# A change to a kernel

A Trainium2 kernel in raw Bass. Each change is traced through the code before it is run; then its result is given, and at the end why.

## The inputs

From the reference program:

~~~python
kernel_name = 'mk_adaln_attn_ffn_d1_seqx_r8_a3d344'
~~~

The reference program's inputs, by name, type and shape:

~~~text
x: float32 [4, 256, 256]
fside_BxSxS_0: float32 [4, 256, 256]
cond_512: float32 [4, 64]
L0_cond_w: float32 [256]
L0_cond_u: float32 [256]
L0_attn_in_proj_w: float32 [256, 1160]
L0_attn_conv_weight: float32 [4, 512]
L0_attn_conv_bias: float32 [512]
L0_attn_A_log: float32 [8]
L0_attn_dt_bias: float32 [8]
L0_attn_D_param: float32 [8]
L0_attn_norm_scale: float32 [512]
L0_attn_out_proj_w: float32 [512, 256]
L0_cond2_w: float32 [256]
L0_cond2_u: float32 [256]
L0_ffn_w1: float32 [1024, 256]
L0_ffn_b1: float32 [1024]
L0_ffn_ln_g: float32 [1024]
L0_ffn_ln_b: float32 [1024]
L0_ffn_w2: float32 [256, 1024]
L0_ffn_b2: float32 [256]
~~~

## The kernel

This version passes the check below. Parts that the changes do not touch are left out, as marked.

~~~python
from contextlib import ExitStack
import numpy as np
import concourse.bass as bass
from concourse import mybir
F32 = mybir.dt.float32
BF16 = mybir.dt.bfloat16
ALU = mybir.AluOpType
ACT = mybir.ActivationFunctionType
AX_X = mybir.AxisListType.X
P = 128
ROUND = 12582912.0
EXP_CAP = 30.0
DEN_FLOOR = 1e-8
SCALE_FLOOR = 1e-5
EPS = 1e-5
# ... lines 16 to 43 stand in the diff
        def sem(name):
            return ctx.enter_context(nc.semaphore(name))
        banks = ctx.enter_context(nc.psum_tensor("banks", [P, 8, 512], F32))
        X = [banks[:, 0, :], banks[:, 1, :]]
        TB = banks[:, 2, :]
        SB = banks[:, 3, :]
        LB = [banks[:, 4, :], banks[:, 5, :]]
        LL = banks[:, 4:6, :]
        OB = [SB, TB]
        def decay_banks(b, c):
            return banks[:, 0:2, :] if b == B - 1 and c == 1 else LL
        def h_bank(i, g):
            return TB if i < 2 else X[g] if i % 2 == 0 else LB[g]
        YB = [banks[:, 6, :], banks[:, 7, :]]
        YT = [YB[1], SB]
        ident = sb("ident", [P, P])
        ones = sb("ones", [P, P])
# ... lines 61 to 70 stand in the diff
        fdec = sb("fdec", [P, B])
        fout = sb("fout", [P, B])
        rfout = sb("rfout", [P, B])
        ew = sb("ew", [P, 2 * CT])
        eew = sb("eew", [P, 2 * CT])
        decay = sb("decay", [P, 2, CT, B])
        heads = sb("heads", [P, 3, NH])
        expa = sb("expa", [P, NH])
# ... lines 79 to 86 stand in the diff
        w1T = sb("w1T", [P, CT, NI], BF16)
        w2T = sb("w2T", [P, IT, C], BF16)
# ... lines 89 to 100 stand in the diff
        Gs = sb("Gs", [P, 2, 2, CT * T])
        th = sb("th", [P, CT * T])
        RT = sb("RT", [P, 2, CT * T])
        uT = sb("uT", [P, 2, CT, T])
        R2 = sb("R2", [P, 3, TT, C])
        bce = sb("bce", [NS, 2 * T])
        bcf = sb("bcf", [NS, 2, 2 * T])
# ... lines 108 to 119 left out
        cv = sb("cv", [P, FT, T])
        vv = sb("vv", [P, 2, TT, DI])
        dv = sb("dv", [P, TT, DI])
        vs = sb("vs", [P, DI])
        zs = sb("zs", [P, 2, TT, DI])
        dec = sb("dec", [P, TT, NH, P])
        scm = sb("scm", [P, TT, P])
        st = sb("st", [NS, DI])
        yy = sb("yy", [P, TT, DI])
# ... lines 129 to 145 left out
        q1T = sb("q1T", [P, CT, B * T], BF16)
        Ef = E[:].rearrange("p b w k t -> p (b w k t)").rearrange("p (n i f) -> p n i f", n=3, i=2)
        U, G, Y = Ef[:, 0], Ef[:, 1], Ef[:, 2]
        def y_row(i):
            return Y[:, i % 3] if i % 3 < 2 else Fs[:].rearrange("p w k t -> p (w k t)")[:, 0:NI]
        TH = wn[:, 1, 0:NI]
        Q2 = wn[:, 0].rearrange("p (i f) -> p i f", i=2)
# ... lines 153 to 166 left out
        q2T = yzT[:].rearrange("p c f t -> p (c f t)").bitcast(BF16).rearrange("p (i k t) -> p i k t", i=2, k=IT)
        ot = sb("ot", [P, 2, C])
# ... lines 169 to 194 stand in the diff
        dts = sem("dts")
        dte_ok, la_ok = sem("dte_ok"), sem("la_ok")
# ... lines 197 to 212 left out
        hq_ok, q1_ok, q1_ps, q1T_ok = sem("hq_ok"), sem("q1_ok"), sem("q1_ps"), sem("q1T_ok")
# ... lines 214 to 222 left out
        LAST = B - 1
        def halves(bank):
# ... lines 225 to 263 stand in the diff
                load(out[i // TT, (i % TT) * P:(i % TT + 1) * P, :], ot[:, i % 2], out_st[i % 2])
            for i in range(2):
                sp.wait_ge(out_st[i], 16 * (NT // 2))
        @block.gpsimd
        def _(pool):
# ... lines 269 to 282 left out
            def times_v(b, w0, w1):
                pool.wait_ge(ek_ok, b + 1)
                if b >= 2:
# ... lines 286 to 292 stand in the diff
                pool.wait_ge(ev_ok, 2 * b + 2)
                pool.tensor_tensor(Fs[:, w], Fs[:, w], E[:, b % 2, 1 + w], ALU.add).then_inc(fe_ok, 1)
# ... lines 295 to 298 left out
            def second_ratio(b):
                pool.wait_ge(num_ok, b + 1)
                pool.wait_ge(recs_ok, b + 1)
                if b >= 1:
                    pool.wait_ge(r2_ps, b)
                pool.tensor_tensor(RT[:, 1], Fs[:, 1, 1], Gs[:, 1, 0], ALU.mult).then_inc(rat2_ok, 1)
            def log_decays(b, c):
# ... lines 306 to 308 left out
                pool.tensor_tensor(dec[:, c], tri[:].unsqueeze(1).broadcast_to([P, NH, P]),
                                   la[:, b % 2, c, :].unsqueeze(2).broadcast_to([P, NH, P]), ALU.mult)\
                    .then_inc(lt_ok, 1)
            def skip_term(b, c):
# ... lines 313 to 318 left out
                pool.tensor_tensor(by_head(dv[:, c]), by_head(vv[:, b % 2, c]),
                                   heads[:, 2, :].unsqueeze(2).broadcast_to([P, NH, HD]), ALU.mult).then_inc(dv_ok, 1)
# ... lines 321 to 324 left out
            def state_values(b):
# ... lines 326 to 329 left out
                pool.tensor_tensor(by_head(vs[:]), by_head(vv[:, b % 2, 0]),
                                   grow[:, 0, :].unsqueeze(2).broadcast_to([P, NH, HD]), ALU.mult).then_inc(vs_ok, 1)
            def rsqrt(mv, r, n, src, mid, done, k, scale, eps):
                pool.tensor_scalar(mv, src, scale, eps, ALU.mult, ALU.add).then_inc(mid, 1)
# ... lines 334 to 344 left out
            def quantise_h(b):
                pool.wait_ge(hq_ok, b + 1)
                pool.wait_ge(hss_ok, b + 1)
                for c in range(TT):
                    last = pool.tensor_scalar(h0[:, c], h0[:, c], hq[:, c:c + 1], ROUND, ALU.mult, ALU.add)
                last.then_inc(q1_ok, 1)
            def residual_bias(b):
                if b == 0:
                    pool.wait_ge(b2_in, 16)
                pool.wait_ge(x2_ok, b + 1)
                pool.tensor_tensor(xb2[:, TT * b:TT * b + TT, :], x2[:],
                                   b2b[:].unsqueeze(1).broadcast_to([P, TT, C]), ALU.add).then_inc(xb2_ok, 1)
# ... lines 357 to 391 left out
            for b in range(-1, B):
                now, proj, wkv = b >= 0, b + 1 <= LAST, b + 2 <= LAST
                if b >= 1:
                    norm_h(b - 1)
                if now and wkv:
# ... lines 397 to 399 left out
                if wkv:
# ... lines 401 to 404 left out
                if wkv:
# ... lines 406 to 414 left out
                if b == LAST:
                    ffn_bias(0)
# ... lines 417 to 425 stand in the diff
                    if b == -1:
                        log_decays(b + 1, 0)
# ... lines 428 to 437 left out
                if wkv:
# ... lines 439 to 441 left out
            ffn_step(3)
            for k in range(4, NT + 4):
# ... lines 444 to 459 stand in the diff
            def make_D(b):
                act.wait_ge(gs_ok, 2 * b)
                for w in range(2):
                    for ct in range(CT):
                        dst = D[:, w, 0:2 * CT * T].rearrange("p (k c t) -> p k c t", k=2, c=CT)[:, :, ct, :]
# ... lines 465 to 474 stand in the diff
                    act.wait_ge(h0_ok, b - 2)
                act.activation(R2[:, b % 3].rearrange("p a c -> p (a c)"), TB, ACT.Copy).then_inc(r2_ok, 1)
            def features(b):
# ... lines 478 to 481 left out
                act.activation(bce[:], X[0][0:NS, :], ACT.Exp).then_inc(bce_ok, 1)
# ... lines 483 to 486 left out
                act.activation(bcf[:, b % 2], X[0][0:NS, :], ACT.Identity, bias=1.0).then_inc(bcx_ok, 1)
                act.wait_ge(sm_ps, b + 1)
                act.activation(bte[:], X[1][:, TT * NH:TT * NH + NS], ACT.Exp).then_inc(bte_ok, 1)
                act.activation(sm[:, b % 2, 0:TT * NH], X[1][:, 0:TT * NH], ACT.Copy)
                act.activation(sm[:, b % 2, TT * NH:], X[1][:, TT * NH:TT * NH + NS], ACT.Identity, bias=1.0)\
                    .then_inc(sm_ok, 1)
            def conv_last_tap(b, i):
# ... lines 494 to 506 stand in the diff
                act.activation(dty[:], dta[:], ACT.Exp).then_inc(dte_ok, 1)
            def silu_z(b, c):
# ... lines 509 to 512 left out
            def silu_conv(b, c):
# ... lines 514 to 518 left out
                act.activation(vv[:, b % 2, c], X[c], ACT.Silu).then_inc(vv_ok, 1)
            def growths(b):
# ... lines 521 to 524 left out
                act.activation(grow[:].rearrange("p a h -> p (a h)"), SB[:, TT * P:TT * P + 2 * NH], ACT.Exp)\
# ... lines 526 to 531 left out
            def state(b):
# ... lines 533 to 535 left out
                act.activation(st[:], YB[0][0:NS, :], ACT.Copy).then_inc(st_ok, 1)
            def square_y(b, c):
# ... lines 538 to 542 left out
                act.activation(junk[:, c * DI:(c + 1) * DI], YT[c], ACT.Square,
                               accum_out=yss[:, c:c + 1]).then_inc(yss_ok, 1)
            def turned_y(b, c):
# ... lines 546 to 548 left out
                act.activation(yzT[:, c].rearrange("p a t -> p (a t)"), YT[c], ACT.Copy).then_inc(yzT_ok, 1)
            def gate_h(b):
# ... lines 551 to 553 left out
                act.activation(h0[:], x2[:], ACT.Tanh, scale=0.5).then_inc(hth_ok, 1)
            def square_h(b):
# ... lines 556 to 559 left out
                for c in range(TT):
                    last = act.activation(junk[:, c * C:(c + 1) * C], h0[:, c], ACT.Square, accum_out=hss[:, c:c + 1])
                last.then_inc(hss_ok, 1)
# ... lines 563 to 570 stand in the diff
            act.wait_ge(dve_cst, 2)
# ... lines 572 to 578 stand in the diff
            act.wait_ge(w2_in, 16)
# ... lines 580 to 599 stand in the diff
                    act.wait_ge(S_ok, i)
                act.activation(TH, U[:, i % 2], ACT.Tanh, scale=0.5).then_inc(TH_ok, 1)
            def ffn_gelu(i):
# ... lines 603 to 605 left out
                act.activation(G[:, i % 2], U[:, i % 2], ACT.Gelu, scale=0.5, accum_out=gsum[:, i:i + 1])\
                    .then_inc(G_ok, 1)
            def ffn_var(i):
# ... lines 609 to 611 left out
                act.activation(junk2[:], G[:, i % 2], ACT.Square, bias=nmu[:, i:i + 1], accum_out=gvar[:, i:i + 1])\
                    .then_inc(gvar_ok, 1)
            def ffn_scale(i):
                act.wait_ge(Wg_ok, i + 1)
                act.wait_ge(grs_ok, i + 1)
                act.activation(y_row(i), y_row(i), ACT.Copy, scale=grs[:, i:i + 1]).then_inc(Yr_ok, 1)
# ... lines 618 to 621 left out
            def ffn_turned(i, g):
# ... lines 623 to 625 left out
                act.activation(q2T[:, i % 2, 4 * g:4 * g + 4, :].rearrange("p a t -> p (a t)"), YB[g],
                               ACT.Identity, bias=-ROUND).then_inc(q2T_ok, 1)
# ... lines 628 to 648 left out
            for b in range(-1, B):
                now, proj, wkv = b >= 0, b + 1 <= LAST, b + 2 <= LAST
# ... lines 651 to 675 left out
                if b >= 1:
                    turned_q1(b - 1)
# ... lines 678 to 685 stand in the diff
                    ffn_tanh(2)
                if b == LAST - 1:
# ... lines 688 to 692 left out
                    turned_y(b, 1)
                if b == LAST:
# ... lines 695 to 701 stand in the diff
                    growths(b + 1)
                    decays(b + 1, 0)
# ... lines 704 to 719 left out
        def _(dve):
            dve.memset(mhalf[:], -0.5)
            dve.memset(ones[:], 1.0)
            dve.memset(D[:, :, 2 * CT * T:], 0.0)
# ... lines 724 to 741 stand in the diff
            def flat(ap):
                return ap.rearrange("p k t -> p (k t)")
            def scans(b, w):
                e = flat(E[:, b % 2, 0])
                if w == 0:
                    dve.wait_ge(ev_ok, 2 * b + 1)
# ... lines 748 to 778 left out
            def ratio(b):
                dve.wait_ge(recs_ok, b + 1)
                if b >= 1:
                    dve.wait_ge(u_ok, b)
                dve.scalar_tensor_tensor(RT[:, 0], Fs[:, 0, 1], fout[:, b:b + 1], Gs[:, 0, 0], ALU.mult,
                                         ALU.mult).then_inc(rat_ok, 1)
            def gated(b):
                dve.wait_ge(th_ok, b + 1)
                dve.wait_ge(rat_ok, b + 1)
                if b >= 2:
# ... lines 789 to 795 stand in the diff
            dve.tensor_scalar(fdec[:], ctanh[:], 0.25, 0.75, ALU.mult, ALU.add).then_inc(dve_cst, 1)
            dve.wait_ge(ew_ok, 2)
            dve.wait_ge(dve_cst, 3)
            for w in range(2):
                for ct in range(CT):
                    last = dve.tensor_scalar(decay[:, w, ct, :], fdec[:], eew[:, w * CT + ct:w * CT + ct + 1], None,
                                             ALU.mult)
            last.then_inc(dec_ok, 1)
            dve.wait_ge(dec_ok, 1)
            dve.wait_ge(mask_ok, 1)
            for w in range(2):
                for ct in range(CT):
                    dst = D[:, w, 0:L].rearrange("p (k c t) -> p k c t", k=2, c=CT)[:, :, ct, :]
                    last = dve.tensor_scalar(dst, starts[:], decay[:, w, ct, 0:1], None, ALU.mult)
            last.then_inc(D_ok, 1)
            scans(0, 0)
            dve.reciprocal(rfout[:], fout[:])
            scans(0, 1)
# ... lines 814 to 821 stand in the diff
                .then_inc(wmean_ok, 1)
            dve.wait_ge(wmean_ok, 1)
            dve.reciprocal(wrec[:], wmean[:]).then_inc(wmean_ok, 1)
# ... lines 825 to 829 left out
            def clip_weights(i):
                dve.wait_ge(wrnd_ok, i + 1)
                dve.tensor_scalar(wn[:, i], wn[:, i], ROUND + 1.0, ROUND - 1.0, ALU.min, ALU.max).then_inc(wclip_ok, 1)
# ... lines 833 to 841 left out
            def conv_taps(b, i):
                dve.wait_ge(cv0_ok, 2 * b + i + 1)
                for n in range(2 * PAD):
                    back, j = n // 2 + 1, n % 2
                    ft = 2 * i + j
# ... lines 847 to 853 stand in the diff
                bias = heads[:, 1, :].unsqueeze(1).broadcast_to([P, TT, NH])
                logit = sm[:, b % 2, 0:TT * NH].rearrange("p (a h) -> p a h", a=TT)
# ... lines 856 to 862 stand in the diff
                        dve.wait_ge(dts, DT_STEPS * b + k)
                    if k == 2:
# ... lines 865 to 867 left out
                    if k == 0:
                        ins = dve.tensor_tensor(dtx[:], logit, bias, ALU.add)
# ... lines 870 to 893 left out
            def mask_scores(b):
                dve.wait_ge(sc_ps, b + 1)
                dve.wait_ge(grow_ok, b + 1)
                dve.tensor_tensor(scm[:], SB[:, 0:TT * P].rearrange("p (c s) -> p c s", c=TT),
                                  tri[:].unsqueeze(1).broadcast_to([P, TT, P]), ALU.mult).then_inc(scm_ok, 1)
            def attend(b, c):
                dve.wait_ge(scm_ok, b + 1)
                dve.wait_ge(dex_ok, TT * b + c + 1)
                dve.tensor_tensor(dec[:, c], dec[:, c], scm[:, c].unsqueeze(1).broadcast_to([P, NH, P]), ALU.mult)\
                    .then_inc(att_ok, 1)
            def y_scale(b):
# ... lines 905 to 907 left out
                dve.tensor_tensor(by_head(yy[:, 1]), by_head(YB[0]), grow[:, 1, :].unsqueeze(2).broadcast_to(
                    [P, NH, HD]), ALU.mult).then_inc(ty_ok, 1)
            def norm_gate(b, c):
# ... lines 911 to 916 left out
                dve.scalar_tensor_tensor(yy[:, c], YT[c], yr[:, c:c + 1], zs[:, b % 2, c],
                                         ALU.mult, ALU.mult)\
# ... lines 919 to 924 stand in the diff
                dve.tensor_tensor(x2[:], halves(YB[0]), xn[:, b], ALU.add).then_inc(x2_ok, 1)
            def ffn_in(b):
                dve.wait_ge(hth_ok, b + 1)
                dve.wait_ge(r2_ok, b + 1)
# ... lines 929 to 957 left out
            def ffn_mean(i):
                dve.wait_ge(G_ok, i + 1)
                dve.tensor_scalar(nmu[:, i:i + 1], gsum[:, i:i + 1], -1.0 / NI, None, ALU.mult).then_inc(nmu_ok, 1)
# ... lines 961 to 995 left out
            def ffn_out(i):
                dve.wait_ge(fo_ps, i + 1)
                dve.wait_ge(xb2_ok, B)
# ... lines 999 to 1024 left out
            for b in range(-1, B):
                now, proj, wkv = b >= 0, b + 1 <= LAST, b + 2 <= LAST
# ... lines 1027 to 1082 left out
                if wkv:
# ... lines 1084 to 1091 left out
                if wkv:
# ... lines 1093 to 1104 left out
        def _(pe):
            def turn(dst, src, n=P):
                return pe.transpose(dst, src, ident[0:n, 0:n])
            def mm(dst, lhsT, rhs, start, stop):
                return pe.matmul(dst, lhsT, rhs, start=start, stop=stop)
            def turn_4(dst, srcs):
# ... lines 1111 to 1134 stand in the diff
                    .then_inc(q1_ps, 1)
            def features(b):
                u = uT[:, b % 2]
                pe.wait_ge(u_ok, b + 1)
                if b >= 1:
                    pe.wait_ge(vv_ok, TT * b)
                for i, f in enumerate((B0, C0)):
                    for k in range(CT):
                        last = mm(X[0][0:NS, i * T:(i + 1) * T], inw[:, k, f:f + NS], u[:, k, :], k == 0, k == CT - 1)
                last.then_inc(bc_ps, 1)
                for c in range(TT):
                    for k in range(CT):
                        mm(X[1][:, c * NH:(c + 1) * NH], u[:, k, c * P:(c + 1) * P], inw[:, k, DT0:DT0 + NH], k == 0,
                           k == CT - 1)
                for k in range(CT):
                    last = mm(X[1][:, TT * NH:TT * NH + NS], u[:, k, 0:P], inw[:, k, B0:B0 + NS], k == 0, k == CT - 1)
                last.then_inc(sm_ps, 1)
            def conv_in(b):
                for i in range(2):
# ... lines 1154 to 1159 left out
                    for j in range(2):
                        for k in range(CT):
                            f = X0 + (2 * i + j) * P
                            last = mm(X[i][:, j * T:(j + 1) * T], inw[:, k, f:f + P], uT[:, b % 2, k, :], k == 0,
                                      k == CT - 1)
                    last.then_inc(xp_ps, 1)
            def gate_in(b):
                for c in range(TT):
                    if b >= 1:
                        pe.wait_ge(dex_ok, TT * b)
                    for k in range(CT):
                        last = mm(LB[c], uT[:, b % 2, k, c * P:(c + 1) * P], inw[:, k, Z0:Z0 + DI], k == 0,
                                  k == CT - 1)
                    last.then_inc(z_ps, 1)
            def conv_turns(b):
                pe.wait_ge(tap_ok, 4 * PAD * (b + 1))
                for c in range(TT):
                    turn_4(X[c], [cv[:, ft, c * P:(c + 1) * P] for ft in range(FT)]).then_inc(cvT_ps, 1)
            def scores(b):
                pe.wait_ge(bcf_ok, b + 1)
# ... lines 1180 to 1187 stand in the diff
                mm(SB[:, TT * P:TT * P + NH], late[:], la[:, b % 2, 0, :], True, True)
                mm(SB[:, TT * P + NH:TT * P + 2 * NH], tri[:], la[:, b % 2, 1, :], True, True).then_inc(sc_ps, 1)
            def log_decays(b, c):
# ... lines 1191 to 1197 left out
                for g in range(NH // HG):
                    heads_g = dec[:, c, g * HG:(g + 1) * HG, :].rearrange("p h s -> p (h s)")
                    last = mm(decay_banks(b, c)[:, g], late[:], heads_g, True, True)
                last.then_inc(ll_ps, 1)
            def within(b, c):
                dst = YT[c]
# ... lines 1204 to 1212 left out
                if c == 0:
                    mm(dst, ident[:], dv[:, 0], True, False)
                for h in range(NH):
                    last = mm(dst[:, h * HD:(h + 1) * HD], dec[:, c, h, :], vv[:, b % 2, c, h * HD:(h + 1) * HD],
                              c == 1 and h == 0, c == 0 and h == NH - 1)
                if c == 1:
                    pe.wait_ge(skip_ok, b + 1)
                    last = mm(dst, ident[:], yy[:, 1], False, True)
                last.then_inc(y_ps, 1)
            def state(b):
# ... lines 1223 to 1226 left out
                mm(YB[0][0:NS, :], sm[:, b % 2, TT * NH:], vs[:], True, True).then_inc(st_ps, 1)
            def between(b):
                pe.wait_ge(st_ok, b + 1)
                mm(YB[0], bcf[:, b % 2, T + P:T + 2 * P], st[:], True, True).then_inc(yi_ps, 1)
            def y_turns(b, c):
                pe.wait_ge(yz_ok, TT * b + c + 1)
                turn_4(YT[c], [yy[:, c, ft * P:(ft + 1) * P] for ft in range(FT)]).then_inc(yzT_ps, 1)
            def project(b):
# ... lines 1235 to 1237 left out
                for c in range(TT):
                    pe.wait_ge(yzT_ok, TT * b + c + 1)
                    for ft in range(FT):
                        last = mm(YB[0][:, c * C:(c + 1) * C], yzT[:, c, ft, :], outw[:, ft, :], ft == 0,
# ... lines 1242 to 1278 stand in the diff
                        pe.wait_ge(q1T_ok, i + 1)
                elif i < 4:
                    pe.wait_ge(dex_ok, TT * B)
                else:
                    pe.wait_ge(U_ok, 2 * (i - 1))
                for k in range(CT):
                    last = mm(h_bank(i, g), q1T[:, k, i * P:(i + 1) * P], w1T[:, k, g * 512:(g + 1) * 512], k == 0,
                              k == CT - 1)
                last.then_inc(h_ps, 1)
            def ffn_turns(i):
                pe.wait_ge(Q2_ok, i + 1)
                for g in range(2):
                    if i >= 1:
                        pe.wait_ge(q2T_ok, 2 * (i - 1) + g + 1)
                    else:
                        pe.wait_ge(x2_ok, B)
                    turn_4(YB[g], [Q2[:, i % 2, (4 * g + k) * P:(4 * g + k + 1) * P] for k in range(4)])\
                        .then_inc(q2_ps, 1)
            def ffn_down(i):
                if i >= 2:
                    pe.wait_ge(ot_ok, i - 1)
                for k in range(IT):
                    if k % 4 == 0:
                        pe.wait_ge(q2T_ok, 2 * i + k // 4 + 1)
                    last = mm(OB[i % 2][:, 0:C], q2T[:, i % 2, k, :], w2T[:, k, :], k == 0, k == IT - 1)
                last.then_inc(fo_ps, 1)
# ... lines 1305 to 1315 left out
            for b in range(-1, B):
                now, proj, wkv = b >= 0, b + 1 <= LAST, b + 2 <= LAST
# ... lines 1318 to 1339 left out
                    y_turns(b, 0)
                if b >= 1:
# ... lines 1342 to 1358 stand in the diff
                    y_turns(b, 1)
                if b == LAST - 1:
# ... lines 1361 to 1369 stand in the diff
                    log_decays(b + 1, 1)
            ffn_step(2)
            ffn_step(3)
# ... lines 1373 to 1389 stand in the diff
    args.append(nc.dram_tensor("out_0_dram", shape, F32, kind="ExternalOutput").ap())
    build(nc, *args)
    r = run_bass_kernel_spmd(nc, [arrays], core_ids=[0])
    return r.results[0]["out_0_dram"]
~~~

## The check

Each version is built for the chip and then run in the instruction-level simulator with its race detector on. The run must end, and the outputs must be finite and agree with the reference within bounds. A version can fail by a data race, a semaphore race, a deadlock, NaN or inf, wrong values, a read of memory that it has not written, or a refusal by the build. The simulator fills memory that was never written with NaN and refuses most reads of bytes that still belong to an earlier tile.

## Change 1, to the kernel above

~~~diff
--- before.py
+++ after.py
@@ -16,28 +16,28 @@
 RMS_EPS = 1e-6
 QMAX = 127.0
 ATANH = [1.0 / (2 * k + 1) for k in range(1, 8)]
-def build(nc, x, fside, cond, wkv1_w, wkv1_u, in_w, conv_w, conv_b, a_log, dt_bias, d_param, norm_scale,
-          out_w, wkv2_w, wkv2_u, w1, b1, ln_g, ln_b, w2, b2, out):
+def build(nc, x, xT, kT, cond, prm, hprm, in_w, out_w, w1, w2, b1, ln_g, ln_b, b2, out):
     B, T, C = x.shape
     TE = cond.shape[1]
-    TAPS, DI = conv_w.shape
-    NH = a_log.shape[0]
+    NH = hprm.shape[1]
+    DI = out_w.shape[0]
     HD = DI // NH
     NS = (in_w.shape[1] - 2 * DI - NH) // 2
-    NI = w1.shape[0]
+    NI = w1.shape[2]
     CT = C // P
     TT = T // P
     FT = DI // P
     IT = NI // P
     NT = B * TT
+    TAPS = (prm.shape[1] - 4 * CT - 2 * FT) // FT
     PAD = TAPS - 1
     Z0, X0, B0, C0, DT0 = 0, DI, 2 * DI, 2 * DI + NS, 2 * DI + 2 * NS
     HG = 512 // P
     assert CT == 2 and TT == 2 and C == 256 and DI == 512 and NS == 64 and NI == 1024
     R_W1, R_W2, R_U1, R_U2 = 0, CT, 2 * CT, 3 * CT
-    NR1 = 4 * CT
-    R_NS, R_CB, R_CV = 0, FT, 2 * FT
-    NR2 = R_CV + TAPS * FT
+    R_NS = 4 * CT
+    R_CB, R_CV = R_NS + FT, R_NS + 2 * FT
+    NR = R_CV + TAPS * FT
     with ExitStack() as ctx:
         def sb(name, shape, dt=F32):
             return ctx.enter_context(nc.sbuf_tensor(name, shape, dt))
@@ -61,10 +61,7 @@
         tri = sb("tri", [P, P])
         late = sb("late", [P, P])
         starts = sb("starts", [P, CT, T])
-        rows = sb("rows", [NR1, P])
-        cols = sb("cols", [P, NR1])
-        rows2 = sb("rows2", [NR2, P])
-        cols2 = sb("cols2", [P, NR2])
+        cols = sb("cols", [P, NR])
         condb = sb("condb", [P, B, TE])
         csum = sb("csum", [P, B])
         ctanh = sb("ctanh", [P, B])
@@ -79,8 +76,6 @@
         inw = sb("inw", [P, CT, in_w.shape[1]])
         outw = sb("outw", [P, FT, C])
         wn = sb("wn", [P, 2, NI * CT])
-        w1n = wn[:, 0].rearrange("p (a c) -> p a c", a=IT)
-        w2n = wn[:, 1].rearrange("p (a c) -> p a c", a=CT)
         wabs = sb("wabs", [P, 2])
         wmean = sb("wmean", [P, 2])
         wrec = sb("wrec", [P, 2])
@@ -89,12 +84,12 @@
         lnbb = sb("lnbb", [P, NI])
         b2b = sb("b2b", [P, C])
         mhalf = sb("mhalf", [P, 2])
-        kn = sb("kn", [P, B, TT, C])
-        b1b = kn[:, 0:2].rearrange("p b a c -> p (b a c)")
-        lngb = kn[:, 2:4].rearrange("p b a c -> p (b a c)")
+        vT = sb("vT", [P, B, CT * T])
+        xcT = sb("xcT", [P, B, CT * T])
+        b1b = vT[:, 0:2].rearrange("p b f -> p (b f)")
+        lngb = xcT[:, 0:2].rearrange("p b f -> p (b f)")
         xn = sb("xn", [P, B, TT, C])
         xb2 = xn[:].rearrange("p b a c -> p (b a) c")
-        vT = sb("vT", [P, 2, CT * T])
         E = sb("E", [P, 2, 3, 2, CT * T])
         D = sb("D", [P, 2, 2 * CT * T + 1])
         Fs = sb("Fs", [P, 2, 2, CT * T])
@@ -169,26 +164,25 @@
         k_in = [sem(f"k_in{b}") for b in range(B)]
         x_in = [sem(f"x_in{b}") for b in range(B)]
         out_st = [sem(f"out_st{i}") for i in range(2)]
-        rows_in, cond_in, heads_in, rows2_in = sem("rows_in"), sem("cond_in"), sem("heads_in"), sem("rows2_in")
+        xT_in = [sem(f"xT_in{b}") for b in range(B)]
+        cols_in, cond_in, heads_in = sem("cols_in"), sem("cond_in"), sem("heads_in")
         w1_in, w2_in, inw_in, outw_in = sem("w1_in"), sem("w2_in"), sem("inw_in"), sem("outw_in")
         b2_in, ln_in = sem("b2_in"), sem("ln_in")
         c_pool = sem("c_pool")
         ident_ok = sem("ident_ok")
         mask_ok = sem("mask_ok")
         dve_cst = sem("dve_cst")
-        cols_ps, cols_ok = sem("cols_ps"), sem("cols_ok")
         ew_ok, ct_ok = sem("ew_ok"), sem("ct_ok")
         dec_ok = sem("dec_ok")
         expa_ok, outw_ok = sem("expa_ok"), sem("outw_ok")
-        cols2_ps, cols2_ok = sem("cols2_ps"), sem("cols2_ok")
         wabs_ok, wsum_ps, wmean_ok = sem("wabs_ok"), sem("wsum_ps"), sem("wmean_ok")
-        wrnd_ok, wclip_ok, wT_ps, wT_ok = sem("wrnd_ok"), sem("wclip_ok"), sem("wT_ps"), sem("wT_ok")
-        kT_ps, v_ok, kmin_ok, ek_ok = sem("kT_ps"), sem("v_ok"), sem("kmin_ok"), sem("ek_ok")
+        wrnd_ok, wclip_ok, wT_ok = sem("wrnd_ok"), sem("wclip_ok"), sem("wT_ok")
+        kmin_ok, ek_ok = sem("kmin_ok"), sem("ek_ok")
         ev_ok, D_ok = sem("ev_ok"), sem("D_ok")
         fs_ok, fe_ok, gs_ok, nd_ok = (sem(n) for n in ("fs_ok", "fe_ok", "gs_ok", "nd_ok"))
         den_ok, prod_ok, rec_ok, recs_ok = sem("den_ok"), sem("prod_ok"), sem("rec_ok"), sem("recs_ok")
         rat_ok, num_ok, rat2_ok = sem("rat_ok"), sem("num_ok"), sem("rat2_ok")
-        xT_ps, th_ok, u_ok, r2_ps, r2_ok = sem("xT_ps"), sem("th_ok"), sem("u_ok"), sem("r2_ps"), sem("r2_ok")
+        th_ok, u_ok, r2_ps, r2_ok = sem("th_ok"), sem("u_ok"), sem("r2_ps"), sem("r2_ok")
         bc_ps, sm_ps = sem("bc_ps"), sem("sm_ps")
         bce_ok, bcx_ok, sm_ok, bte_ok = sem("bce_ok"), sem("bcx_ok"), sem("sm_ok"), sem("bte_ok")
         bcf_ok, btf_ok = sem("bcf_ok"), sem("btf_ok")
@@ -225,39 +219,36 @@
             return bank.rearrange("p (a n) -> p a n", a=2)
         def by_head(ap):
             return ap.rearrange("p (h d) -> p h d", h=NH)
-        W_BANKS = [YB[0], YB[1], SB]
-        W_TURNS = 8
         block = ctx.enter_context(nc.Block())
         @block.sync
         def _(sp):
             def load(dst, src, done):
                 sp.dma_start(dst, src).then_inc(done, 16)
             def load_k(b):
-                load(kn[:, b], fside[b].rearrange("(a p) c -> p a c", p=P), k_in[b])
+                load(vT[:, b], kT[b].rearrange("p c t -> p (c t)"), k_in[b])
+            def load_xT(b):
+                load(xcT[:, b], xT[b].rearrange("p c t -> p (c t)"), xT_in[b])
             def load_x(b):
                 load(xn[:, b], x[b].rearrange("(a p) c -> p a c", p=P), x_in[b])
-            load(rows[R_W1:R_W1 + CT, :], wkv1_w.rearrange("(a p) -> a p", p=P), rows_in)
             load_k(0)
-            load(rows[R_U1:R_U1 + CT, :], wkv1_u.rearrange("(a p) -> a p", p=P), rows_in)
-            load(w1n, w1.rearrange("(a p) c -> p a c", p=P), w1_in)
-            load(w2n, w2.rearrange("(a p) c -> p a c", p=P), w2_in)
+            load_xT(0)
+            load(inw[:], in_w.rearrange("(a p) c -> p a c", p=P), inw_in)
             load_k(1)
-            load(inw[:], in_w.rearrange("(a p) c -> p a c", p=P), inw_in)
-            load_x(1)
-            for i, v in enumerate((a_log, dt_bias, d_param)):
-                load(heads[:, i, :], v.unsqueeze(0).broadcast_to([P, NH]), heads_in)
-            load(rows2[R_NS:R_NS + FT, :], norm_scale.rearrange("(a p) -> a p", p=P), rows2_in)
-            load(rows2[R_CB:R_CB + FT, :], conv_b.rearrange("(a p) -> a p", p=P), rows2_in)
-            load(rows2[R_CV:R_CV + TAPS * FT, :], conv_w.rearrange("j (a p) -> (j a) p", p=P), rows2_in)
+            load(wn[:, 0], w1.rearrange("p a n -> p (a n)"), w1_in)
+            load(wn[:, 1], w2.rearrange("p a n -> p (a n)"), w2_in)
+            load_xT(1)
             load(outw[:], out_w.rearrange("(a p) c -> p a c", p=P), outw_in)
-            load(b2b[:], b2.unsqueeze(0).broadcast_to([P, C]), b2_in)
             for b in range(2, B):
                 load_k(b)
+                load_xT(b)
+            for b in range(B):
                 load_x(b)
+            load(b2b[:], b2.unsqueeze(0).broadcast_to([P, C]), b2_in)
             load(lnbb[:], ln_b.unsqueeze(0).broadcast_to([P, NI]), ln_in)
-            sp.wait_ge(kT_ps, 2)
+            sp.wait_ge(ev_ok, 4)
+            sp.wait_ge(kmin_ok, 2)
             load(b1b, b1.unsqueeze(0).broadcast_to([P, NI]), ln_in)
-            sp.wait_ge(kT_ps, 4)
+            sp.wait_ge(th_ok, 2)
             load(lngb, ln_g.unsqueeze(0).broadcast_to([P, NI]), ln_in)
             for i in range(NT):
                 sp.wait_ge(ot_ok, i + 1)
@@ -286,7 +277,7 @@
                     pool.wait_ge(gs_ok, 2 * (b - 1))
                 Eb = E[:, b % 2]
                 pool.tensor_tensor(Eb[:, w0:w1, 1, :], Eb[:, w0:w1, 0, :],
-                                   vT[:, b % 2].unsqueeze(1).broadcast_to([P, w1 - w0, CT * T]), ALU.mult)\
+                                   vT[:, b].unsqueeze(1).broadcast_to([P, w1 - w0, CT * T]), ALU.mult)\
                     .then_inc(ev_ok, 1)
             def add_own(b, w):
                 pool.wait_ge(fs_ok, 2 * b + w + 1)
@@ -417,9 +408,9 @@
                 if b == -1:
                     pool.wait_ge(mask_ok, 3)
                     pool.wait_ge(outw_in, 16)
-                    pool.wait_ge(cols2_ok, 1)
+                    pool.wait_ge(cols_in, 16)
                     for ft in range(FT):
-                        last = pool.tensor_scalar(outw[:, ft, :], outw[:, ft, :], cols2[:, R_NS + ft:R_NS + ft + 1],
+                        last = pool.tensor_scalar(outw[:, ft, :], outw[:, ft, :], cols[:, R_NS + ft:R_NS + ft + 1],
                                                   1.0, ALU.mult, ALU.mult)
                     last.then_inc(outw_ok, 1)
                 if proj:
@@ -444,16 +435,9 @@
                 ffn_step(k)
         @block.scalar
         def _(act):
-            for w, v in ((R_W2, wkv2_w), (R_U2, wkv2_u)):
-                act.dma_start(rows[w:w + CT, :], v.rearrange("(a p) -> a p", p=P)).then_inc(rows_in, 16)
+            act.dma_start(cols[:], prm).then_inc(cols_in, 16)
             act.dma_start(condb[:], cond.unsqueeze(0).broadcast_to([P, B, TE])).then_inc(cond_in, 16)
-            act.dma_start(xn[:, 0], x[0].rearrange("(a p) c -> p a c", p=P)).then_inc(x_in[0], 16)
-            def wkv_v(b):
-                act.wait_ge(kT_ps, b + 1)
-                if b >= 2:
-                    act.wait_ge(ev_ok, 2 * (b - 1))
-                    act.wait_ge(kmin_ok, b - 1)
-                act.activation(vT[:, b % 2], TB, ACT.Copy).then_inc(v_ok, 1)
+            act.dma_start(heads[:], hprm.unsqueeze(0).broadcast_to([P, 3, NH])).then_inc(heads_in, 16)
             def wkv_exp(b):
                 act.wait_ge(kmin_ok, b + 1)
                 act.activation(E[:, b % 2, :, 0, :], E[:, b % 2, :, 0, :], ACT.Exp).then_inc(ek_ok, 1)
@@ -465,10 +449,10 @@
                         last = act.activation(dst, starts[:], ACT.Copy, scale=decay[:, w, ct, b:b + 1])
                 last.then_inc(D_ok, 1)
             def gate_x(b):
-                act.wait_ge(xT_ps, b + 1)
+                act.wait_ge(xT_in[b], 16)
                 if b >= 1:
                     act.wait_ge(u_ok, b)
-                act.activation(th[:], TB, ACT.Tanh, scale=0.5).then_inc(th_ok, 1)
+                act.activation(th[:], xcT[:, b], ACT.Tanh, scale=0.5).then_inc(th_ok, 1)
             def ratio2(b):
                 act.wait_ge(r2_ps, b + 1)
                 if b >= 3:
@@ -494,13 +478,11 @@
                 act.wait_ge(xp_ps, 2 * b + i + 1)
                 if b >= 1:
                     act.wait_ge(cvT_ps, TT * b)
-                else:
-                    act.wait_ge(cols2_ok, 1)
                 for j in range(2):
                     ft = 2 * i + j
                     w, cb = R_CV + (TAPS - 1) * FT + ft, R_CB + ft
                     last = act.activation(cv[:, ft, :], X[i][:, j * T:(j + 1) * T], ACT.Identity,
-                                          bias=cols2[:, cb:cb + 1], scale=cols2[:, w:w + 1])
+                                          bias=cols[:, cb:cb + 1], scale=cols[:, w:w + 1])
                 last.then_inc(cv0_ok, 1)
             def softplus_exp(b):
                 act.wait_ge(dts, DT_STEPS * b + 2)
@@ -563,8 +545,7 @@
             def turned_q1(b):
                 act.wait_ge(q1_ps, b + 1)
                 act.activation(q1T[:, :, b * T:(b + 1) * T], halves(TB), ACT.Identity, bias=-ROUND).then_inc(q1T_ok, 1)
-            wkv_v(0)
-            act.wait_ge(cols_ok, 1)
+            act.wait_ge(cols_in, 16)
             act.activation(ew[:], cols[:, 0:2 * CT], ACT.Exp).then_inc(ew_ok, 1)
             act.wait_ge(ew_ok, 1)
             act.activation(eew[:], ew[:], ACT.Exp, scale=-1.0).then_inc(ew_ok, 1)
@@ -572,7 +553,6 @@
             act.activation(ctanh[:], csum[:], ACT.Tanh, scale=0.5).then_inc(ct_ok, 1)
             wkv_exp(0)
             gate_x(0)
-            wkv_v(1)
             spare = dec[:].rearrange("p c h s -> p (c h s)")
             act.wait_ge(w1_in, 16)
             act.activation(spare, wn[:, 0], ACT.Abs, accum_out=wabs[:, 0:1]).then_inc(wabs_ok, 1)
@@ -580,20 +560,17 @@
             act.wait_ge(wabs_ok, 1)
             act.activation(spare, wn[:, 1], ACT.Abs, accum_out=wabs[:, 1:2]).then_inc(wabs_ok, 1)
             make_D(1)
-            act.wait_ge(heads_in, 48)
+            act.wait_ge(heads_in, 16)
             act.activation(expa[:], heads[:, 0, :], ACT.Exp).then_inc(expa_ok, 1)
             act.wait_ge(wmean_ok, 2)
             for i in range(2):
                 act.activation(wn[:, i], wn[:, i], ACT.Identity, bias=ROUND, scale=wrec[:, i:i + 1])\
                     .then_inc(wrnd_ok, 1)
             wkv_exp(1)
-            def weight_turned(g):
-                act.wait_ge(wT_ps, g + 1)
-                if g < 4:
-                    dst = w1T[:, g // 2, (g % 2) * 512:(g % 2 + 1) * 512]
-                else:
-                    dst = w2T[:, 2 * (g - 4):2 * (g - 4) + 2, :].rearrange("p a c -> p (a c)")
-                act.activation(dst, W_BANKS[g % len(W_BANKS)], ACT.Identity, bias=-ROUND).then_inc(wT_ok, 1)
+            def weight_done(i):
+                act.wait_ge(wclip_ok, i + 1)
+                dst = (w1T, w2T)[i][:].rearrange("p a n -> p (a n)")
+                act.activation(dst, wn[:, i], ACT.Identity, bias=-ROUND).then_inc(wT_ok, 1)
             def ffn_tanh(i):
                 act.wait_ge(U_ok, 2 * (i + 1))
                 if i >= 1:
@@ -678,8 +655,8 @@
                 if wkv:
                     gate_x(b + 2)
                 if b == -1:
-                    for g in range(W_TURNS):
-                        weight_turned(g)
+                    weight_done(0)
+                    weight_done(1)
                 if b == LAST - 1:
                     ffn_gelu(0)
                 if b == LAST:
@@ -695,7 +672,6 @@
                     ffn_step(2)
                 if b + 3 <= LAST:
                     make_D(b + 3)
-                    wkv_v(b + 3)
                 if proj:
                     silu_conv(b + 1, 0)
                     silu_conv(b + 1, 1)
@@ -724,18 +700,16 @@
             dve.memset(Gs[:, :, 1, CT * T - 1:], 0.0).then_inc(dve_cst, 1)
             dve.wait_ge(cond_in, 16)
             dve.reduce_sum(csum[:], condb[:], AX_X).then_inc(dve_cst, 1)
-            dve.wait_ge(cols_ps, 1)
-            dve.tensor_copy(cols[:], X[0][:, 0:NR1]).then_inc(cols_ok, 1)
             def wkv_min(b):
-                dve.wait_ge(v_ok, b + 1)
+                dve.wait_ge(k_in[b], 16)
                 if b >= 2:
                     dve.wait_ge(fe_ok, 2 * (b - 1))
-                dve.tensor_scalar(E[:, b % 2, 0, 0, :], vT[:, b % 2], EXP_CAP, None, ALU.min)
+                dve.tensor_scalar(E[:, b % 2, 0, 0, :], vT[:, b], EXP_CAP, None, ALU.min)
                 for w in range(2):
                     for ct in range(CT):
                         r = R_U1 + w * CT + ct
                         last = dve.tensor_scalar(E[:, b % 2, 1 + w, 0, ct * T:(ct + 1) * T],
-                                                 vT[:, b % 2, ct * T:(ct + 1) * T], cols[:, r:r + 1], EXP_CAP,
+                                                 vT[:, b, ct * T:(ct + 1) * T], cols[:, r:r + 1], EXP_CAP,
                                                  ALU.add, ALU.min)
                 last.then_inc(kmin_ok, 1)
             L = 2 * CT * T
@@ -789,7 +763,7 @@
                     dve.wait_ge(z_ps, 2 * (b - 1))
                 dve.scalar_tensor_tensor(uT[:, b % 2].rearrange("p c t -> p (c t)"), th[:], 1.0, RT[:, 0], ALU.add,
                                          ALU.mult).then_inc(u_ok, 1)
-            dve.wait_ge(cols_ok, 1)
+            dve.wait_ge(cols_in, 16)
             wkv_min(0)
             dve.wait_ge(ct_ok, 1)
             dve.tensor_scalar(fout[:], ctanh[:], 0.05, 0.45, ALU.mult, ALU.add)
@@ -814,8 +788,6 @@
             sums(0, 0)
             sums(0, 1)
             floor_den(0)
-            dve.wait_ge(cols2_ps, 1)
-            dve.tensor_copy(cols2[:], X[1][:, 0:NR2]).then_inc(cols2_ok, 1)
             den_product(0)
             dve.wait_ge(wsum_ps, 1)
             dve.tensor_scalar(wmean[:], SB[:, 0:2], 1.0 / (NI * C), SCALE_FLOOR, ALU.mult, ALU.max)\
@@ -847,7 +819,7 @@
                     w = R_CV + (PAD - back) * FT + ft
                     if n >= 2:
                         dve.wait_ge(tap_ok, 2 * PAD * (2 * b + i) + n - 1)
-                    dve.scalar_tensor_tensor(cv[:, ft, back:], X[i][:, j * T:(j + 1) * T - back], cols2[:, w:w + 1],
+                    dve.scalar_tensor_tensor(cv[:, ft, back:], X[i][:, j * T:(j + 1) * T - back], cols[:, w:w + 1],
                                              cv[:, ft, back:], ALU.mult, ALU.add).then_inc(tap_ok, 1)
             def softplus(b, first, end):
                 by_head_2 = expa[:].unsqueeze(1).broadcast_to([P, TT, NH])
@@ -856,7 +828,7 @@
                 for k in range(first, end):
                     if k == 0:
                         if b == 0:
-                            dve.wait_ge(heads_in, 48)
+                            dve.wait_ge(heads_in, 16)
                             dve.wait_ge(expa_ok, 1)
                         dve.wait_ge(sm_ok, b + 1)
                     else:
@@ -919,6 +891,7 @@
                     .then_inc(yz_ok, 1)
             def residual(b):
                 dve.wait_ge(o_ps, b + 1)
+                dve.wait_ge(x_in[b], 16)
                 if b >= 1:
                     dve.wait_ge(xb2_ok, b)
                     dve.wait_ge(hth_ok, b)
@@ -1111,24 +1084,19 @@
                 for i, src in enumerate(srcs):
                     last = turn(dst[:, i * P:(i + 1) * P], src)
                 return last
-            def k_turns(b):
-                pe.wait_ge(k_in[b], 16)
-                turn_4(TB, [kn[:, b, a, ct * P:(ct + 1) * P] for ct in range(CT) for a in range(TT)])\
-                    .then_inc(kT_ps, 1)
-            def x_turns(b):
-                pe.wait_ge(x_in[b], 16)
-                pe.wait_ge(v_ok, b + 1)
-                turn_4(TB, [xn[:, b, a, ct * P:(ct + 1) * P] for ct in range(CT) for a in range(TT)])\
-                    .then_inc(xT_ps, 1)
             def r2_turns(b):
                 pe.wait_ge(rat2_ok, b + 1)
-                pe.wait_ge(th_ok, b + 1)
-                pe.wait_ge(v_ok, min(b + 2, B))
+                if b >= 1:
+                    pe.wait_ge(r2_ok, b)
+                if b >= 3:
+                    pe.wait_ge(q1T_ok, b - 2)
                 turn_4(TB, [RT[:, 1, ct * T + a * P:ct * T + (a + 1) * P] for a in range(TT) for ct in range(CT)])\
                     .then_inc(r2_ps, 1)
             def q1_turns(b):
                 pe.wait_ge(q1_ok, b + 1)
                 pe.wait_ge(r2_ok, min(b + 3, B))
+                if b >= 1:
+                    pe.wait_ge(q1T_ok, b)
                 if b >= LAST - 2:
                     pe.wait_ge(U_ok, 2 if b == LAST - 2 else 4)
                 turn_4(TB, [h0[:, c, ct * P:(ct + 1) * P] for ct in range(CT) for c in range(TT)])\
@@ -1180,8 +1148,6 @@
                 pe.wait_ge(la_ok, b + 1)
                 if b >= 1:
                     pe.wait_ge(yzT_ok, TT * b)
-                else:
-                    pe.wait_ge(wT_ok, W_TURNS)
                 for c in range(TT):
                     mm(SB[:, c * P:(c + 1) * P], bcf[:, b % 2, c * P:(c + 1) * P],
                        bcf[:, b % 2, T + c * P:T + (c + 1) * P], True, True)
@@ -1242,37 +1208,15 @@
                                   ft == FT - 1)
                 last.then_inc(o_ps, 1)
             pe.wait_ge(ident_ok, 1)
-            k_turns(0)
-            pe.wait_ge(rows_in, 16 * 4)
-            turn(X[0][:, 0:NR1], rows[:], NR1).then_inc(cols_ps, 1)
-            x_turns(0)
-            pe.wait_ge(th_ok, 1)
-            k_turns(1)
-            pe.wait_ge(rows2_in, 16 * 3)
-            turn(X[1][:, 0:NR2], rows2[:], NR2).then_inc(cols2_ps, 1)
             pe.wait_ge(wabs_ok, 2)
             pe.wait_ge(dve_cst, 1)
             mm(SB[:, 0:2], ones[:], wabs[:], True, True).then_inc(wsum_ps, 1)
-            def weight_turns(g):
-                if g % 4 == 0:
-                    pe.wait_ge(wclip_ok, g // 4 + 1)
-                if g == 2:
-                    pe.wait_ge(wmean_ok, 1)
-                if g >= len(W_BANKS):
-                    pe.wait_ge(wT_ok, g - len(W_BANKS) + 1)
-                if g < 4:
-                    srcs = [w1n[:, (g % 2) * 4 + k, (g // 2) * P:(g // 2 + 1) * P] for k in range(4)]
-                else:
-                    srcs = [w2n[:, k % 2, (2 * (g - 4) + k // 2) * P:(2 * (g - 4) + k // 2 + 1) * P]
-                            for k in range(4)]
-                turn_4(W_BANKS[g % len(W_BANKS)], srcs).then_inc(wT_ps, 1)
             pe.wait_ge(inw_in, 16)
-            pe.wait_ge(cols_ok, 1)
-            pe.wait_ge(cols2_ok, 1)
             def ffn_up(i, g):
                 pe.wait_ge(q1T_ok, i // TT + 1)
                 if i < 2:
                     if i == 0 and g == 0:
+                        pe.wait_ge(wT_ok, 2)
                         pe.wait_ge(r2_ok, B)
                     else:
                         pe.wait_ge(U_ok, 2 * i + g)
@@ -1342,17 +1286,8 @@
                     q1_turns(b - 1)
                 if b == LAST - 1:
                     ffn_up(1, 0)
-                if wkv:
-                    if b >= 1:
-                        pe.wait_ge(q1T_ok, b)
-                    else:
-                        pe.wait_ge(r2_ok, b + 2)
-                    x_turns(b + 2)
                 if proj:
                     gate_in(b + 1)
-                if b == -1:
-                    for g in range(W_TURNS):
-                        weight_turns(g)
                 if proj:
                     conv_turns(b + 1)
                 if now:
@@ -1361,9 +1296,6 @@
                     ffn_up(1, 1)
                 if now:
                     project(b)
-                if b + 3 <= LAST:
-                    pe.wait_ge(th_ok, b + 3)
-                    k_turns(b + 3)
                 if proj:
                     scores(b + 1)
                     log_decays(b + 1, 0)
@@ -1373,17 +1305,32 @@
             q1_turns(LAST)
             for k in range(4, NT + 3):
                 ffn_step(k)
-_INS = ['x', 'fside_BxSxS_0', 'cond_512', 'L0_cond_w', 'L0_cond_u', 'L0_attn_in_proj_w', 'L0_attn_conv_weight',
-        'L0_attn_conv_bias', 'L0_attn_A_log', 'L0_attn_dt_bias', 'L0_attn_D_param', 'L0_attn_norm_scale',
-        'L0_attn_out_proj_w', 'L0_cond2_w', 'L0_cond2_u', 'L0_ffn_w1', 'L0_ffn_b1', 'L0_ffn_ln_g', 'L0_ffn_ln_b',
-        'L0_ffn_w2', 'L0_ffn_b2']
+def lay_out(inputs):
+    def by_channel(a):
+        b, t, c = a.shape
+        return a.transpose(0, 2, 1).reshape(b, c // P, P, t).transpose(0, 2, 1, 3)
+    def weight(w):
+        n, c = w.shape
+        return w.T.reshape(c // P, P, n).transpose(1, 0, 2)
+    def columns(v):
+        return v.reshape(-1, P).T
+    g = {name: np.asarray(inputs[name]) for name in inputs}
+    order = [("x", g['x']), ("xT", by_channel(g['x'])), ("kT", by_channel(g['fside_BxSxS_0'])),
+             ("cond", g['cond_512']),
+             ("cols", np.concatenate([columns(g[n]) for n in (
+                 'L0_cond_w', 'L0_cond2_w', 'L0_cond_u', 'L0_cond2_u', 'L0_attn_norm_scale',
+                 'L0_attn_conv_bias', 'L0_attn_conv_weight')], axis=1)),
+             ("heads", np.stack([g['L0_attn_A_log'], g['L0_attn_dt_bias'], g['L0_attn_D_param']])),
+             ("in_w", g['L0_attn_in_proj_w']), ("out_w", g['L0_attn_out_proj_w']),
+             ("w1", weight(g['L0_ffn_w1'])), ("w2", weight(g['L0_ffn_w2'])), ("b1", g['L0_ffn_b1']),
+             ("ln_g", g['L0_ffn_ln_g']), ("ln_b", g['L0_ffn_ln_b']), ("b2", g['L0_ffn_b2'])]
+    return [(name, np.ascontiguousarray(a)) for name, a in order]
 def kernel(**inputs):
     import concourse.bacc as bacc
     from concourse.bass_utils import run_bass_kernel_spmd
     nc = bacc.Bacc("TRN2", target_bir_lowering=False, num_devices=1)
     arrays, args = {}, []
-    for name in _INS:
-        a = np.ascontiguousarray(inputs[name])
+    for name, a in lay_out(inputs):
         arrays[f"in_{name}_dram"] = a
         args.append(nc.dram_tensor(f"in_{name}_dram", a.shape, mybir.dt.from_np(a.dtype), kind="ExternalInput").ap())
     shape = inputs['x'].shape
~~~

### Trace

1. The diff, hunk by hunk.
 - Signature, shapes, `NR`: one parameter matrix `prm`; `NI = w1.shape[2]`.
 - Buffers: `rows`, `rows2`, `cols2`, `kn` go. `vT` and `xcT` are `[P, B, CT*T]`, and `b1b`/`lngb` alias their slots 0 and 1.
 - Semaphores: `xT_in`, `cols_in` come; transpose and `v_ok` semaphores go.
 - SP: new loads and waits before the two alias loads.
 - Pool: `vT[:, b]`, `cols`.
 - Act: three DMAs, no `wkv_v`, `gate_x` from SBUF, `weight_done`.
 - DVE: `wkv_min` on `k_in`, `residual` on `x_in`.
 - PE: k, x, column and weight turns go; waits of `r2_turns`, `q1_turns`, `scores`, `ffn_up` change.
 - Host: `lay_out`.

2. Host layout. `by_channel` gives [b, P, CT, t], flat ct*T+t, the order in which the old turns filled TB. `weight(w1)` takes [1024,256] to [128,2,1024], matching `w1T`; `weight(w2)` takes [256,1024] to [128,8,256], matching `w2T`. Each flattens to 2048, the width of `wn[:, i]`. The fourteen entries of `order` match the parameters of `build` one by one.

3. Columns. The concatenation is cond_w 0-1, cond2_w 2-3, cond_u 4-5, cond2_u 6-7, norm 8-11, bias 12-15, taps from 16 at j*FT+a. Constants: R_W2=2, R_U1=4, R_U2=6, R_NS=8, R_CB=12, R_CV=16. They agree. Heads `[3, NH]` broadcast over P matches `[P,3,NH]`, and one DMA gives 16 where both printed waits ask for 16.

4. Who reads `cols` before it lands? Act waits `cols_in` 16 before `ew` and stays past it for `conv_last_tap`. DVE waits before `wkv_min(0)`, hence before the taps. Pool waits before scaling `outw`. Closed. The wait line of `skip_term` is left out; its `vv` comes from act after act's own `heads_in` wait, if it uses `vv_ok`.

5. `vT`. `wkv_min(b)` waits `k_in[b]`, own semaphore per slot. Pool `times_v(b)` waits `ek_ok` b+1, which follows `kmin_ok` b+1, which follows that DMA. Every b has its own slot, so the removed reuse waits protected only vT.

6. Did `v_ok` also protect E? `wkv_min(2)` overwrites E slot 0 and waits `fe_ok` 2, both `add_own(0)`. Each of those waits `ev_ok` 2, so both `times_v(0)` reads are complete. Scan reads of slot 0 are on DVE itself, and the forward ones are reported by `fs_ok`, which `add_own` awaits. The backward ones are covered by DVE's own wait on `gs_ok` in `sums(0, 1)`, which comes before `wkv_min(2)`. Closed for b=2, and b=3 shifts by one.

7. Alias loads. `b1b` overwrites vT slots 0,1 after `ev_ok` 4 (Pool reads of b=0,1) and `kmin_ok` 2 (DVE reads). `lngb` overwrites xcT slots 0,1 after `th_ok` 2; `gate_x` is the only reader. Could SP block something? All other loads are issued earlier, and these counts depend on none of the blocked ones. `ln_in` still totals 48.

8. `xn`. `residual(b)` now waits `x_in[b]` 16. Pool writes `xb2` over the slot only after `x2_ok` b+1, thus after that wait. Closed.

9. TB, with B=4. The old waits show that `r2_turns(n)` runs in iteration n-1, before `q1_turns(n-2)`: the removed `pe.wait_ge(r2_ok, b + 2)` and the kept `r2_ok, min(b+3, B)` fit only this. The call line itself is left out.
 - n=0: first use of TB.
 - n=1: waits `r2_ok` 1, act has read n=0.
 - n=2: waits `r2_ok` 2; no q1 turn yet.
 - n=3: waits `r2_ok` 3 and `q1T_ok` 1; q1(0), issued in iteration 1, has been read.
 `q1_turns(0)` waits `r2_ok` 3; `q1_turns(1)` waits `r2_ok` 4, `q1T_ok` 1, `U_ok` 2; `q1_turns(3)` waits `q1T_ok` 3. No unread contents are overwritten.

10. TB in the FFN. `ffn_up(0,0)` waits `q1T_ok` 1 and `r2_ok` 4. `ffn_up(1,0)` waits `U_ok` 2, and the printed `q1T_ok, i + 1` in that branch means 2, so q1(1) is read. These do not change.

11. SB without `wT_ok` in `scores(0)`. The last earlier access is the DVE read of `SB[:, 0:2]` into `wmean`. DVE itself waits `wmean_ok` 1 before going on, and the softplus chain comes later on DVE. `scores(0)` waits `la_ok` 1, a product of that chain, so the read is over. YB[0], YB[1] and X have no setup users left; `features(0)` starts after `u_ok` 1 and `inw_in`.

12. Weights. `weight_done(i)` waits `wclip_ok` i+1 and writes `w1T`, then `w2T`. The first consumer, `ffn_up(0,0)`, waits `wT_ok` 2, and `ffn_down` is later on PE. `Q2` and `TH` reuse `wn`: both are downstream of U, hence of `h_ps`, hence of `wT_ok` 2. The cast is the earlier `Identity` with `bias=-ROUND` on SBUF, legal on ScalarE.

13. Can act stall in iteration -1? `gate_x(1)` waits `xT_in[1]` and `u_ok` 1 as before. `weight_done` waits for the two clips, on which the old weight path also waited at this place. PE waits less than before. No cycle appears.

14. `th`: `gate_x(b)` still waits `u_ok` b before overwriting. E as U/G/Y is entered after `ffn_up(0,0)`, behind `r2_ok` 4, so all WKV work is done.

15. Space. vT and xcT total 16384 B against 8192+4096; rows, rows2, cols, cols2 fall from 1152 to 128. Growth is 3072 B per partition. Printed buffers come to about 193 KB with TE=64, against about 208 KiB usable on the Trainium skill's SBUF page; `yzT`, `h0`, `x2` and the junk buffers are left out, some possibly aliases, so the total cannot be formed. It is a residual risk.

16. Weighing. No race, missing wait or wrong index was found. The riskiest new access is the `r2_turns(3)` write of TB after `q1_turns(0)`, closed by `pe.wait_ge(q1T_ok, b - 2)`; next is `b1b` over vT, closed by `ev_ok` 4 and `kmin_ok` 2. The forecast is a pass, with space as the main doubt.

Verdict before the run: it passes the check (chance of passing: 82 in 100).

### Result

The version passed the check. It also gave the right result on a Trainium2 chip.

## Why change 1 passed

A near version failed with a data race:

~~~text
RaceCondition: Single-core race (core 0)
READ(vT) without proper synchronization with prior op WRITE(vT) that updates ln_in to 32, but this READ only waited on ln_in >= 0. The prior op is SDMA packets on HWDGE queue of SP (qSPDynamicHW) engines 0,1,2,3,4,5,6,7,8,9,10,11,12,13,14,15 (#18 on engine 0).
Prior Instruction I-72 :  SP DMACopy wait:S[kmin_ok]>=2 out=[dt.float32@vT_set:[[2048, 128], [1, 1024]]] in=[dt.float32@in_b1_dram_set:[[0, 128], [1, 1024]]] queue=qSPDynamicHW mode=Copy oob_is_err=True cce_op=AluOpType.bypass single_packet=False ant_dge_precooked=True  update:S[ln_in]+=16
[cut]
~~~

From that version to this one:

~~~diff
--- before.py
+++ after.py
@@ -710,5 +710,5 @@
                         r = R_U1 + w * CT + ct
                         last = dve.tensor_scalar(E[:, b % 2, 1 + w, 0, ct * T:(ct + 1) * T],
-                                                 vT[:, b % 2, ct * T:(ct + 1) * T], cols[:, r:r + 1], EXP_CAP,
+                                                 vT[:, b, ct * T:(ct + 1) * T], cols[:, r:r + 1], EXP_CAP,
                                                  ALU.add, ALU.min)
                 last.then_inc(kmin_ok, 1)
@@ -1087,11 +1087,15 @@
             def r2_turns(b):
                 pe.wait_ge(rat2_ok, b + 1)
-                if b >= 2:
-                    pe.wait_ge(q1T_ok, b - 1)
+                if b >= 1:
+                    pe.wait_ge(r2_ok, b)
+                if b >= 3:
+                    pe.wait_ge(q1T_ok, b - 2)
                 turn_4(TB, [RT[:, 1, ct * T + a * P:ct * T + (a + 1) * P] for a in range(TT) for ct in range(CT)])\
                     .then_inc(r2_ps, 1)
             def q1_turns(b):
                 pe.wait_ge(q1_ok, b + 1)
-                pe.wait_ge(r2_ok, min(b + 2, B))
+                pe.wait_ge(r2_ok, min(b + 3, B))
+                if b >= 1:
+                    pe.wait_ge(q1T_ok, b)
                 if b >= LAST - 2:
                     pe.wait_ge(U_ok, 2 if b == LAST - 2 else 4)
~~~

The exposed place is `b1b`, an alias of `vT[:, 0:2]` that SP overwrites with `b1` in the middle of the run. SP first waits `ev_ok` 4 and `kmin_ok` 2. These cover the Pool and DVE reads for b=0 and b=1, and nothing later. The load is therefore safe only if no later batch touches slots 0 and 1. In `wkv_min`, `vT[:, b, ct * T:(ct + 1) * T]` sends b=2 and b=3 to slots 2 and 3; the `EXP_CAP` read and Pool's `vT[:, b]` do the same.

The near version still had `vT[:, b % 2, ct * T:(ct + 1) * T]`. At b=2 that reads slot 0, and at b=3 slot 1. Both reads come after the second `kmin_ok` in DVE order, so the load's waits do not count them. The message names this write: I-72, released by `kmin_ok`>=2, 1024 elements of a 2048-element row, which is two 512-element slots. It says the reader waited only on `ln_in >= 0`. The printed part does not name the reader, but the index in `wkv_min` is the only access to `vT` that differs between the two versions.

The rule comes from the code and the message: a compute read of an aliased buffer races with the reload if the reload's waits do not cover it and nothing orders it after the reload. The TB waits also differ between the versions, but the message does not concern them. With the near waits and the call order inferred in step 9, `r2_turns(2)` would wait for a `q1T_ok` whose turn PE issues later (likely, not run).

The trace in hindsight. The forecast was right. Steps 5 and 7 decided it: own slots for every b, and a load released by `ev_ok` 4 and `kmin_ok` 2. Step 16 ranked this access second, behind TB.



Step 9 inferred the place of the `r2_turns` calls, whose lines are left out. Step 11 rested on the unprinted link from softplus to `la_ok`. Step 4 left `skip_term` conditional. Step 15's 1152 and 128 bytes imply four taps, the count that the input list gives for `L0_attn_conv_weight`. The simulator pass settles the space doubt and found no race in that run. The correct result on the chip is separate evidence.

To carry over. When a buffer gains one slot per batch and some slots are later reloaded under an alias, check the slot index in every remaining read. One leftover `b % 2` returns to a reloaded slot that the load's waits do not protect.
